# A change to a kernel

A Trainium2 kernel in raw Bass. Each change is traced through the code before it is run; then its result is given, and at the end why.

## The inputs

From the reference program:

~~~python
kernel_name = 'mk_decoder_preln_d2_seqx_r4_b738e9'
~~~

The reference program's inputs, by name, type and shape:

~~~text
x: float32 [8, 256, 512]
ctx_2048: float32 [8, 256, 512]
L0_attn_Wq: float32 [512, 512]
L0_attn_bq: float32 [512]
L0_attn_Wk: float32 [512, 512]
L0_attn_bk: float32 [512]
L0_attn_Wv: float32 [512, 512]
L0_attn_bv: float32 [512]
L0_attn_Wo: float32 [512, 512]
L0_attn_bo: float32 [512]
L0_xattn_ssm_kernel: float32 [32, 512]
L0_xattn_D: float32 [32]
L0_ffn_gate_w: float32 [1251, 512]
L0_ffn_gate_b: float32 [1251]
L0_ffn_vector_pool: float32 [1250, 33, 512]
L1_attn_Wq: float32 [512, 512]
L1_attn_Wk: float32 [512, 512]
L1_attn_Wv: float32 [512, 512]
L1_attn_Wo: float32 [512, 512]
L1_xattn_Wh: float32 [4, 128, 128]
L1_xattn_wg_w: float32 [512, 512]
L1_xattn_wo_w: float32 [512, 512]
L1_xattn_gn_gamma: float32 [512]
L1_xattn_gn_beta: float32 [512]
L1_ffn_Wg: float32 [512, 8]
L1_ffn_bg: float32 [8]
L1_ffn_We: float32 [512, 512]
L1_ffn_be: float32 [512]
~~~

## The kernel

This version passes the check below. Parts that the changes do not touch are left out, as marked.

~~~python
from contextlib import ExitStack
import concourse.bass as bass
from concourse import mybir
import numpy as np
P = 128
B, S, D = 8, 256, 512
TOK = B * S
TILES = TOK // P
TB = S // P
KC = D // P
H, HD = 16, 32
G = H // 4
# ... lines 13 to 22 left out
VCH = 417
# ... lines 24 to 42 left out
def split_product(nc, out, lhs, rhs, start, stop):
    nc.tensor.matmul(out, lhs[0], rhs[0], start=start, stop=False)
    nc.tensor.matmul(out, lhs[0], rhs[1], start=False, stop=False)
    return nc.tensor.matmul(out, lhs[1], rhs[0], start=False, stop=stop)
def attention(nc, first_layer, x_sb, big, ident, consts, t, wv, ld_v, alibi, padded, ahead):
# ... lines 48 to 50 left out
    with ExitStack() as ctx:
        def sb(name, shape, dt=F32):
            return ctx.enter_context(nc.sbuf_tensor(pre + name, shape, dt))
        def sem(name):
            return ctx.enter_context(nc.semaphore(pre + name))
        parts = ("wq", "wo") if A else ("wk", "wq", "wo")
        high = {n: sb(n + "_high", [P, KC, D], F32R) for n in parts}
        low = {n: sb(n + "_low", [P, KC, D], F32R) for n in parts}
# ... lines 59 to 63 left out
        xnT = sb("xnT", [P, KC, S])
# ... lines 65 to 103 left out
        xT_copied, q_copied, q_ready = sem("xT_copied"), sem("q_copied"), sem("q_ready")
# ... lines 105 to 108 left out
        pv_low, xT_low = sem("pv_low"), sem("xT_low")
        w_high = {n: sem(n + "_high") for n in parts}
        w_low = {n: sem(n + "_low") for n in parts}
# ... lines 112 to 121 left out
        def low_part(eng, n):
            for k in range(KC):
                eng.wait_ge(w_high[n], k + 1)
                eng.tensor_tensor(low[n][:, k], raw[n][:, k], high[n][:, k].bitcast(F32), ALU.subtract)\
                    .then_inc(w_low[n], 1)
# ... lines 127 to 161 left out
        def _(pool):
# ... lines 163 to 188 left out
            def kept_keys(b):
                wait_apart(pool, xT_copied, TB * (b + 1), passed_pool)
                nc.gpsimd.tensor_copy(xkT[:, :, 0:START], xnT[:, :, 0:START])
                nc.gpsimd.tensor_copy(xkT[:, :, START:], xnT[:, :, S - RECENT:]).then_inc(xk_ready, 1)
# ... lines 193 to 253 left out
        def _(dve):
# ... lines 255 to 264 left out
            def ln_apply(b, i, got, out, done):
                dve.wait_ge(got, b + 1)
                for t in range(TB):
                    last = nc.vector.tensor_scalar(out[:, t], xt(b, t), mv[:, i, t, 0:1], rstd[:, i, t:t + 1],
                                                   ALU.subtract, ALU.mult)
# ... lines 270 to 344 left out
            def v_copy(n, g):
                dve.wait_ge(pe_v, n + 1)
                c = slice(g * P, g * P + P)
# ... lines 348 to 353 left out
            def pv_low_part(n, g):
                dve.wait_ge(pv_copied, n + 1)
                nc.vector.tensor_tensor(oT_low[:, g], bank[0][:, 0:S], oT_high[:, g].bitcast(F32), ALU.subtract)\
                    .then_inc(pv_low, 1)
            def xT_low_part(b):
                for t in range(TB):
                    dve.wait_ge(xT_copied, TB * b + t + 1)
                    c = slice(t * P, (t + 1) * P)
                    nc.vector.tensor_tensor(xnT_low[:, :, c], bank[t][:].rearrange("p (k q) -> p k q", k=KC),
                                            xnT_high[:, :, c].bitcast(F32), ALU.subtract).then_inc(xT_low, 1)
# ... lines 364 to 453 left out
        def _(act):
            nc.scalar.preload_act_table(ACT.Exp)
            def xT_copy(b):
                for t in range(TB):
                    act.wait_ge(pe_xT, TB * b + t + 1)
                    c, src = slice(t * P, (t + 1) * P), bank[t][:].rearrange("p (k q) -> p k q", k=KC)
                    nc.scalar.activation(xnT_high[:, :, c], src, ACT.Copy)
                    nc.scalar.activation(xnT[:, :, c], src, ACT.Copy).then_inc(xT_copied, 1)
            def q_copy(n, g):
# ... lines 463 to 468 left out
                else:
                    nc.scalar.activation(qT[:, g], bank[0][:, 0:S], ACT.Copy, scale=float(HD) ** -0.5)\
                        .then_inc(q_copied, 1)
            def k_copy(n, g):
                act.wait_ge(pe_k, n + 1)
                for j in (2, 3):
                    last = nc.scalar.activation(kD[32 * j:32 * j + 32, g, j], bank[1][32 * j:32 * j + 32, 0:S],
                                                ACT.Copy)
                last.then_inc(k_act, 1)
            def k_copy_a(b):
                act.wait_ge(pe_k, b + 1)
                for j in (2, 3):
                    last = nc.scalar.activation(kD[32 * j:32 * j + 32, :, j],
                                                bank[1][32 * j:32 * j + 32, 0:4 * NKEY]
                                                .rearrange("p (g k) -> p g k", g=G), ACT.Copy)
# ... lines 484 to 498 left out
            def turn_copy(n):
                act.wait_ge(pe_t, n + 1)
                last = nc.scalar.activation(probT[:, 2:4], ps_t[:, 1].rearrange("p (j q) -> p j q", j=2), ACT.Copy)
                if not A:
                    last = nc.scalar.activation(probT1[:], bank[2][:].rearrange("p (j q) -> p j q", j=4), ACT.Copy)
                last.then_inc(pT_act, 1)
            def pv_copy(n, g):
                act.wait_ge(pe_pv, n + 1)
                nc.scalar.activation(oT_high[:, g], bank[0][:, 0:S], ACT.Copy).then_inc(pv_copied, 1)
            def oT_copy(b):
                for t in range(TB):
# ... lines 510 to 518 left out
                    nc.scalar.activation(dst, src, ACT.Copy).then_inc(oT_copied, 1)
            def high_part(n, loaded, count):
                act.wait_ge(loaded, count)
                for k in range(KC):
                    nc.scalar.activation(high[n][:, k], raw[n][:, k], ACT.Copy).then_inc(w_high[n], 1)
# ... lines 524 to 568 left out
        def _(pe):
# ... lines 570 to 576 left out
            def parts_of(n, k, c):
                return high[n][:, k, c], low[n][:, k, c]
            def project_q(n, g):
                c = slice(g * P, (g + 1) * P)
                for k in range(KC):
                    last = split_product(nc, bank[0][:, 0:S], parts_of("wq", k, c), (xnT_high[:, k], xnT_low[:, k]),
                                         k == 0, k == KC - 1)
                last.then_inc(pe_q, 1)
            def project_k(n, g):
                c = slice(g * P, (g + 1) * P)
                for k in range(KC):
                    last = split_product(nc, bank[1][:, 0:S], parts_of("wk", k, c), (xnT_high[:, k], xnT_low[:, k]),
# ... lines 589 to 600 left out
            def project_v(n, g):
                c = slice(g * P, (g + 1) * P)
                for t in range(1 if A else TB):
                    out = bank[1][0:NKEY, 0:P] if A else bank[1][:, t * P:(t + 1) * P]
                    for k in range(KC):
                        lhs = xkT[:, k] if A else xnT[:, k, t * P:(t + 1) * P]
# ... lines 607 to 631 left out
            def apply_probs(n, g):
                pe.wait_ge(pT_dve, n + 1)
                pe.wait_ge(pT_act, n + 1)
                for j in range(4):
                    c = slice(g * P + j * HD, g * P + (j + 1) * HD)
# ... lines 637 to 642 left out
            def project_out(b, t):
                for k in range(KC):
                    c = slice(t * P, (t + 1) * P)
                    last = split_product(nc, ps_t[:, t], (oT_high[:, k, c], oT_low[:, k, c]),
                                         parts_of("wo", k, slice(0, D)), k == 0, k == KC - 1)
# ... lines 648 to 650 left out
            turn_x(0, xn, normed, pe_xT, xT_copied)
            pe.wait_ge(ld_k, 16)
            pe.wait_ge(xT_copied, TB)
            pe.wait_ge(xT_low, TB)
# ... lines 655 to 658 left out
            for n in parts[:-1]:
                pe.wait_ge(w_low[n], KC)
# ... lines 661 to 675 left out
            pe.wait_ge(w_low["wo"], KC)
            def slot(b, g, first, last):
# ... lines 678 to 696 left out
                if g == 2 and not last:
                    pe.wait_ge(xT_copied, TB * (b + 2))
                    pe.wait_ge(xT_low, TB * (b + 2))
# ... lines 700 to 721 left out
                if g == 1:
# ... lines 723 to 725 left out
                    if not last:
                        pe.wait_ge(q_copied, pn + 1)
                        pe.wait_ge(v_copied, pn + 1)
                        turn_x(b + 1, xn, normed, pe_xT, xT_copied)
# ... lines 730 to 776 left out
def convolution(nc, big, t, toep, cext, toep_in, cext_in):
    with ExitStack() as ctx:
        def sb(name, shape, dt=F32):
            return ctx.enter_context(nc.sbuf_tensor("b_" + name, shape, dt))
        def sem(name):
            return ctx.enter_context(nc.semaphore("b_" + name))
# ... lines 783 to 785 left out
        ps = ctx.enter_context(nc.psum_tensor("b_ps", [P, 2, KC, 512], F32))
# ... lines 787 to 803 left out
            with sp.Fori(1, CH // 2) as m:
                for u in range(2):
                    head(2 * m + u, u, m)
        @block.gpsimd
        def _(pool):
            def pairs(h, u, m):
                pool.wait_ge(cext_in[u], 16 * (m + 1))
                wait(pool, conv, h - 1)
                c = cext[:, u]
                whole = bass.AP(c.tensor, c.offset, [list(c.ap[0]), list(c.ap[1]), [B, NDEL], [1, CW]])
                one = bass.AP(c.tensor, c.offset, [list(c.ap[0]), list(c.ap[1]), [0, NDEL], [1, CW]])
                nc.gpsimd.tensor_tensor(pair[:, u], whole, one, ALU.mult).then_inc(paired, 1)
            def wrap(h, u):
                pool.wait_ge(multiplied, h + 1)
                low = prod[:, u, :, 0:4, 0:4 * B]
                nc.gpsimd.tensor_tensor(low, low, prod[:, u, :, 4:8, CW:CEXT * B], ALU.add).then_inc(wrapped, 1)
            for h in range(2):
                pairs(h, h, 0)
            with pool.Fori(0, CH // 2 - 1) as m:
                for u in range(2):
                    pairs(2 * m + u + 2, u, m + 1)
                    wrap(2 * m + u, u)
            for h in range(CH - 2, CH):
                wrap(h, h % 2)
        @block.scalar
        def _(act):
            def head(h, u, m):
                wait(act, multiplied, h - 1)
                nc.scalar.activation(qx[:, u, :, 0:CW], big[:, :, bass.ds(h * CW, CW)], ACT.Copy)
                nc.scalar.activation(qx[:, u, :, CW:], big[:, :, bass.ds(h * CW, 3 * B)], ACT.Copy)\
                    .then_inc(extended, 1)
            loop(act, head)
        @block.tensor
        def _(pe):
            def head(h, u, m):
                pe.wait_ge(toep_in[u], 16 * (m + 1))
                pe.wait_ge(paired, h + 1)
                wait(pe, multiplied, h - 1)
                for lb in range(KC):
                    for mb in range(lb + 1):
                        last = nc.tensor.matmul(ps[:, u, lb, 0:NDEL * CW], toep[:, u, (lb - mb) * P:(lb - mb + 1) * P],
                                                pair[:, u, mb].rearrange("p d c -> p (d c)"),
                                                start=(mb == 0), stop=(mb == lb))
                last.then_inc(conv, 1)
            loop(pe, head)
        @block.vector
        def _(dve):
            for u in range(2):
                nc.vector.memset(prod[:, u, :, 4:8, 0:4 * B], 0.0).then_inc(zeroed, 1)
                nc.vector.memset(prod[:, u, :, 4:8, CW:], 0.0).then_inc(zeroed, 1)
            dve.wait_ge(zeroed, 4)
            def multiply(h, u):
                dve.wait_ge(conv, h + 1)
                dve.wait_ge(extended, h + 1)
                wait(dve, reduced, h - 1)
                y = ps[:, u, :, 0:NDEL * CW].rearrange("p k (d c) -> p k d c", d=NDEL)
                q, f = qx[:, u], prod[:, u]
                qs, fs = list(q.ap[1]), list(f.ap[1])
                one = bass.AP(q.tensor, q.offset, [list(q.ap[0]), qs, [0, NDEL], [1, CW]])
                to = bass.AP(f.tensor, f.offset + 3 * CEXT * B, [list(f.ap[0]), fs, [CEXT * B + B, NDEL], [1, CW]])
                nc.vector.tensor_tensor(to, y, one, ALU.mult)
                other = bass.AP(q.tensor, q.offset + B, [list(q.ap[0]), qs, [B, 3], [1, CW]])
                nc.vector.tensor_tensor(f[:, :, 0:3, 0:CW], y[:, :, 1:4], other, ALU.mult)\
                    .then_inc(multiplied, 1)
            def reduce(h, u):
                wait_apart(dve, wrapped, h + 1, passed)
                nc.vector.tensor_reduce(big[:, :, bass.ds(h * CW, CW)],
                                        prod[:, u, :, :, 0:CW].rearrange("p k r c -> p k c r"),
                                        AX.X, ALU.add).then_inc(reduced, 1)
            def head(h, u, m):
                multiply(h, u)
                if not (isinstance(h, int) and h == 0):
                    reduce(h - 1, 1 - u)
            loop(dve, head)
            reduce(CH - 1, 1)
def router(nc, x_sb, big, ident, t, alibi, gathered, ahead):
    R = 4
    NG = 3 * VCH
    with ExitStack() as ctx:
        def sb(name, shape, dt=F32):
# ... lines 884 to 896 stand in the diff
        st, mv = sb("st", [P, 2, 6]), sb("mv", [P, 2, 2])
        ve, rstd, mhalf = sb("ve", [P, 2]), sb("rstd", [P, 2]), sb("mhalf", [P, 1])
        ps = ctx.enter_context(nc.psum_tensor("c_ps", [P, 2, 3, 512], F32))
        ps_y = ctx.enter_context(nc.psum_tensor("c_ps_y", [P, 512], F32))
        ps_x = ctx.enter_context(nc.psum_tensor("c_ps_x", [P, 512], F32))
# ... lines 902 to 908 stand in the diff
        def loop(eng, body):
            M = TILES // R
            for u in range(R):
                body(u, u, 0, True, False)
            with eng.Fori(1, M - 1) as m:
                for u in range(R):
                    body(R * m + u, u, m, False, False)
            for u in range(R):
                body(R * (M - 1) + u, u, M - 1, False, True)
        def x_tile(n):
            return x_sb[:, bass.ds(n * D, D)]
# ... lines 920 to 926 stand in the diff
            sp.dma_start(slope[:], t["slope"]).then_inc(rel_in, 16)
            ahead(sp)
        @block.scalar
        def _(act):
            def cut(n, u, m):
                wait(act, pe_y, n - 1)
                b = m * (R // TB) + u // TB
                src = big[:].rearrange("p k (q b) -> p k q b", b=B)[:, :, (u % TB) * P:(u % TB + 1) * P, bass.ds(b, 1)]
                nc.scalar.activation(yT[:, u % 2].rearrange("p k (q one) -> p k q one", one=1), src, ACT.Copy)\
                    .then_inc(y_cut, 1)
# ... lines 937 to 947 stand in the diff
                    turned(n + 1, (u + 1) % R)
                if not (last and u >= R - 3):
                    cut(n + 3, (u + 3) % R, m + (u + 3) // R)
            loop(act, tile)
        @block.tensor
        def _(pe):
            def turn_y(n, u):
                pe.wait_ge(y_cut, n + 1)
                wait(pe, added, n)
                for k in range(KC):
                    last = nc.tensor.transpose(ps_y[:, k * P:(k + 1) * P], yT[:, u % 2, k], ident[:])
                last.then_inc(pe_y, 1)
            def turn_x(n, u):
                pe.wait_ge(normed, n + 1)
                wait(pe, xT_copied, n)
                for k in range(KC):
                    last = nc.tensor.transpose(ps_x[:, k * P:(k + 1) * P], xn[:, u, k * P:(k + 1) * P], ident[:])
                last.then_inc(pe_x, 1)
# ... lines 966 to 979 stand in the diff
                scores(n, u, (0, 1))
                if not (last and u >= R - 1):
                    turn_x(n + 1, (u + 1) % R)
                scores(n, u, (2,))
                if not (last and u >= R - 2):
                    turn_y(n + 2, (u + 2) % R)
            loop(pe, tile)
        @block.gpsimd
        def _(pool):
            def rstd_of(n, u):
                wait_apart(pool, aggr, n + 1, passed_pool)
                nc.gpsimd.tensor_scalar(ve[:, u % 2:u % 2 + 1], mv[:, u % 2, 1:2], LN_EPS, None, ALU.add)\
                    .then_inc(lnvar, 1)
                pool.wait_ge(lnvar, n + 1)
                nc.gpsimd.tensor_tensor(rstd[:, u % 2:u % 2 + 1], ve[:, u % 2:u % 2 + 1], mhalf[:], ALU.pow)\
                    .then_inc(lnrstd, 1)
            def gather(n, u):
                wait_apart(pool, found, n + 1, passed_pool)
                wait_apart(pool, pe_x, n + 1, passed_pool)
                nc.gpsimd.indirect_dma_start(
                    xn[:, u], None, t["pool"], bass.IndirectOffsetOnAxis(ap=ix[:, u, 0:1], axis=0),
                    bounds_check=NV - 1, oob_is_err=False).then_inc(gathered[u], 16)
# ... lines 1002 to 1007 stand in the diff
            rstd_of(1, 1)
            def tile(n, u, m, first, last):
                if not (first and u == 0):
                    add(n - 1, (u - 1) % R, m if u else m - 1)
                if not (last and u >= R - 2):
                    rstd_of(n + 2, (u + 2) % R)
                gather(n, u)
                if first:
                    pool.wait_ge(rel_in, 32)
                    h = slice(4 * u, 4 * u + 4)
                    nc.gpsimd.tensor_tensor(
                        alibi[:, h], rel[:].rearrange("p (one k) -> p one k", one=1).broadcast_to([P, 4, 2 * P]),
                        slope[:, h].rearrange("p (h one) -> p h one", one=1).broadcast_to([P, 4, 2 * P]),
                        ALU.mult).then_inc(setup, 1)
            loop(pool, tile)
            add(TILES - 1, R - 1, TILES // R - 1)
        @block.vector
        def _(dve):
            def norm_stats(n, u):
                dve.wait_ge(pe_y, n + 1)
                nc.vector.tensor_tensor(x_tile(n), x_tile(n), ps_y[:], ALU.add).then_inc(added, 1)
                wait_apart(dve, added, n + 1, passed)
                nc.vector.bn_stats(st[:, u % 2], x_tile(n)).then_inc(stats, 1)
                wait_apart(dve, stats, n + 1, passed)
                nc.vector.bn_aggr(mv[:, u % 2], st[:, u % 2]).then_inc(aggr, 1)
            def norm(n, u):
                dve.wait_ge(lnrstd, n + 1)
                wait(dve, chosen, n - R + 1)
                nc.vector.tensor_scalar(xn[:, u], x_tile(n), mv[:, u % 2, 0:1], rstd[:, u % 2:u % 2 + 1],
                                        ALU.subtract, ALU.mult).then_inc(normed, 1)
            def bias(n, u):
                dve.wait_ge(scored, n + 1)
                s = sc[:, u % 2]
                nc.vector.tensor_tensor(s.rearrange("p (c g) -> p c g", c=3), ps[:, u % 2, :, 0:VCH],
                                        gb[:].rearrange("p (c g) -> p c g", c=3), ALU.add).then_inc(biased, 1)
            def largest(n, u):
                wait_apart(dve, biased, n + 1, passed)
                nc.vector.max(top[:, u % 2], sc[:, u % 2]).then_inc(maxed, 1)
# ... lines 1046 to 1060 stand in the diff
            loop(dve, tile)
def load_head(eng, t, h, cT, decay, done):
    eng.dma_start(cT, t["ctxT"][h]).then_inc(done, 16)
    eng.dma_start(decay, t["decay"][h]).then_inc(done, 16)
def retention(nc, big, t, o_sb, ahead):
    CHUNK = 512
    NCH = TOK // CHUNK
    with ExitStack() as ctx:
        def sb(name, shape, dt=F32):
            return ctx.enter_context(nc.sbuf_tensor("e_" + name, shape, dt))
        def sem(name):
            return ctx.enter_context(nc.semaphore("e_" + name))
        wh = sb("wh", [P, RH, RD])
        wh_in = sem("wh_in")
        cT = sb("cT", [P, 2, TOK])
        decay = sb("decay", [P, 2, TB, S])
        in_ = [sem("in0"), sem("in1")]
        qT = sb("q_high", [P, TOK], F32R), sb("q_low", [P, TOK], F32R)
        kT = sb("k_high", [P, TOK], F32R), sb("k_low", [P, TOK], F32R)
        v = sb("v_high", [P, TILES, RD], F32R), sb("v_low", [P, TILES, RD], F32R)
        raw, a = sb("raw", [P, TB, S]), sb("a", [P, TB, S])
        aT = sb("a_high", [P, TB, S], F32R), sb("a_low", [P, TB, S], F32R)
        ps_p = [ctx.enter_context(nc.psum_tensor(f"e_ps_p{i}", [P, CHUNK], F32)) for i in range(3)]
        ps_v = [ctx.enter_context(nc.psum_tensor(f"e_ps_v{i}", [P, CHUNK], F32)) for i in range(2)]
        ps_s = ctx.enter_context(nc.psum_tensor("e_ps_s", [P, TB, S], F32))
        ps_o = [ctx.enter_context(nc.psum_tensor(f"e_ps_o{i}", [P, CHUNK], F32)) for i in range(2)]
        pe_p, pe_v, pe_s, pe_o = sem("pe_p"), sem("pe_v"), sem("pe_s"), sem("pe_o")
        p_copied, v_copied = sem("p_copied"), sem("v_copied")
        p_high, v_high, a_high, a_low = (sem(n + "_done") for n in ("p_high", "v_high", "a_high", "a_low"))
        decayed, negated, clamped, o_copied = sem("decayed"), sem("negated"), sem("clamped"), sem("o_copied")
        block = ctx.enter_context(nc.Block())
        def loop(eng, body):
            for h in range(RH):
                body(h, h % 2, h // 2, h == 0, h == RH - 1)
        @block.sync
        def _(sp):
            sp.dma_start(wh[:], t["wh"]).then_inc(wh_in, 16)
            for h in range(2):
                load_head(sp, t, h, cT[:, h], decay[:, h], in_[h])
            ahead(sp)
            for h in range(2, RH):
                sp.wait_ge(pe_v, NCH * (h - 1))
                sp.wait_ge(decayed, h - 1)
                load_head(sp, t, h, cT[:, h % 2], decay[:, h % 2], in_[h % 2])
        @block.tensor
        def _(pe):
            mm = nc.tensor.matmul
            def project(j, h, src):
                wait(pe, p_copied, j - 2)
                mm(ps_p[j % 3][:], wh[:, h], src, start=True, stop=True).then_inc(pe_p, 1)
            def queries(h):
                for c in range(NCH):
                    project(2 * NCH * h + c, h, big[:, h, c * CHUNK:(c + 1) * CHUNK])
            def keys(h, u):
                pe.wait_ge(in_[u], 32 * (h // 2 + 1))
                for c in range(NCH):
                    project(2 * NCH * h + NCH + c, h, cT[:, u, c * CHUNK:(c + 1) * CHUNK])
            def values(h, u):
                for c in range(NCH):
                    wait(pe, v_copied, NCH * h + c - 1)
                    for i in range(4):
                        last = mm(ps_v[c % 2][:, i * P:(i + 1) * P], cT[:, u, (4 * c + i) * P:(4 * c + i + 1) * P],
                                  wh[:, h], start=True, stop=True)
                    last.then_inc(pe_v, 1)
            def scores(h):
                pe.wait_ge(p_copied, 2 * NCH * (h + 1))
                wait(pe, decayed, h)
                for tt in range(TB):
                    for b in range(B):
                        c, q = slice(b * S + tt * P, b * S + (tt + 1) * P), slice(b * S, (b + 1) * S)
                        last = split_product(nc, ps_s[:, tt], [k[:, c] for k in kT], [x[:, q] for x in qT],
                                             b == 0, b == B - 1)
                last.then_inc(pe_s, 1)
            def outputs(h):
                pe.wait_ge(a_low, h + 1)
                pe.wait_ge(v_copied, NCH * (h + 1))
                for ss in range(TB):
                    for half in range(2):
                        wait(pe, o_copied, NCH * h + 2 * ss + half - 1)
                        vs = [x[:].rearrange("p (b t) e -> p b t e", t=TB) for x in v]
                        for tt in range(TB):
                            last = split_product(nc, ps_o[half][:], [x[:, tt, ss * P:(ss + 1) * P] for x in aT],
# ... lines 1143 to 1160 left out
        def _(act):
            def head(h, u, m, first, last):
                def chunk(i, high):
# ... lines 1164 to 1166 left out
                    nc.scalar.activation(high[:, c * CHUNK:(c + 1) * CHUNK], ps_p[i % 3][:], ACT.Copy)\
# ... lines 1168 to 1174 left out
                for c in range(NCH):
                    act.wait_ge(pe_v, NCH * h + c + 1)
                    wait(act, pe_o, NCH * h)
                    nc.scalar.activation(v[0][:, 4 * c:4 * c + 4], ps_v[c % 2][:].rearrange("p (t e) -> p t e", t=4),
                                         ACT.Copy).then_inc(v_high, 1)
            def scores(h):
                act.wait_ge(clamped, h + 1)
                wait(act, pe_o, NCH * h)
                nc.scalar.activation(aT[0][:], a[:], ACT.Copy).then_inc(a_high, 1)
# ... lines 1184 to 1186 left out
        def _(dve):
# ... lines 1188 to 1194 left out
            def low(out, whole, high, ready, count, done):
                dve.wait_ge(ready, count)
                nc.vector.tensor_tensor(out, whole, high.bitcast(F32), ALU.subtract).then_inc(done, 1)
            def head(h, u, m, first, last):
                def chunk(i, parts):
                    s = slice(i % NCH * CHUNK, (i % NCH + 1) * CHUNK)
                    low(parts[1][:, s], ps_p[i % 3][:], parts[0][:, s], p_high, i + 1, p_copied)
# ... lines 1202 to 1205 left out
                for c in range(NCH):
                    if c == 2 and not first:
                        low(aT[1][:], a[:], aT[0][:], a_high, h, a_low)
# ... lines 1209 to 1211 left out
                for c in range(NCH):
                    s = slice(4 * c, 4 * c + 4)
                    low(v[1][:, s], ps_v[c % 2][:].rearrange("p (t e) -> p t e", t=4), v[0][:, s], v_high,
# ... lines 1215 to 1225 left out
            low(aT[1][:], a[:], aT[0][:], a_high, RH, a_low)
            outputs(RH - 1)
def mixing(nc, x_sb, big, ident, o_sb, weights, ld, logitT, xn_rows, ahead):
    with ExitStack() as ctx:
        def sb(name, shape, dt=F32):
            return ctx.enter_context(nc.sbuf_tensor("f_" + name, shape, dt))
        def sem(name):
            return ctx.enter_context(nc.semaphore("f_" + name))
        wgate, wout, gamma, beta, wr, br = weights
        on = sb("on", [P, 2, D])
# ... lines 1236 to 1244 left out
        ps = [ctx.enter_context(nc.psum_tensor(f"f_ps{i}", [P, 512], F32)) for i in range(5)]
        ps_y, ps_w, ps_o, ps_x, ps_l = ps
# ... lines 1247 to 1249 left out
        pe_y, pe_w, pe_o, pe_x, pe_l = (sem(n) for n in ("pe_y", "pe_w", "pe_o", "pe_x", "pe_l"))
        w_high, w_low, gated_high, gated_low = (sem(n) for n in ("w_high", "w_low", "gated_high", "gated_low"))
        relued, scaled, gated, added = sem("relued"), sem("scaled"), sem("gated"), sem("added")
        xT_copied, l_copied, passed, passed_pool = (sem(n) for n in ("xT_copied", "l_copied", "passed",
# ... lines 1254 to 1294 left out
        def _(dve):
# ... lines 1296 to 1299 left out
            def apply(src, n, u, i, out, ready, done):
                dve.wait_ge(ready, n + 1)
                nc.vector.tensor_scalar(out[:, u], tile_of(src, n), mv[:, i, u, 0:1], rstd[:, i, u:u + 1],
                                        ALU.subtract, ALU.mult).then_inc(done, 1)
# ... lines 1304 to 1312 left out
            def norm_x(n, u, m):
# ... lines 1314 to 1317 left out
                wait(dve, pe_x, n - 1)
                wait(dve, stored[u], 16 * m)
                apply(x_sb, n, u, 1, xf, xrstd, xnormed)
            def gate_low(n, u):
                dve.wait_ge(gated_high, n + 1)
                nc.vector.tensor_tensor(wy_low[:, u], wy[:, u], wy_high[:, u].bitcast(F32), ALU.subtract)\
# ... lines 1324 to 1326 left out
            for k in range(KC):
                dve.wait_ge(w_high, k + 1)
                nc.vector.tensor_tensor(wout_low[:, k], wout[:, k], wout_high[:, k].bitcast(F32),
                                        ALU.subtract).then_inc(w_low, 1)
# ... lines 1331 to 1341 left out
        def _(act):
# ... lines 1343 to 1353 left out
            def turned(n, u):
                act.wait_ge(pe_x, n + 1)
                wait(act, pe_l, n - 1)
                nc.scalar.activation(xfT[:, u], ps_x[:].rearrange("p (k q) -> p k q", k=KC), ACT.Copy)\
                    .then_inc(xT_copied, 1)
# ... lines 1359 to 1362 left out
            def gate_high(n, u):
                act.wait_ge(gated, n + 1)
                wait(act, pe_o, n - 1)
                nc.scalar.activation(wy_high[:, u], wy[:, u], ACT.Copy).then_inc(gated_high, 1)
            for k in range(KC):
                nc.scalar.activation(wout_high[:, k], wout[:, k], ACT.Copy).then_inc(w_high, 1)
# ... lines 1369 to 1381 left out
        def _(pe):
# ... lines 1383 to 1395 left out
            def project(n, u):
                pe.wait_ge(gated_low, n + 1)
                wait(pe, added, n)
                for k in range(KC):
                    last = split_product(nc, ps_o[:], (wy_high[:, u, k], wy_low[:, u, k]),
                                         (wout_high[:, k], wout_low[:, k]), k == 0, k == KC - 1)
                last.then_inc(pe_o, 1)
            def turn_x(n, u):
                pe.wait_ge(xnormed, n + 1)
                wait(pe, xT_copied, n)
                for k in range(KC):
                    last = tr(ps_x[:, k * P:(k + 1) * P], xf[:, u, k * P:(k + 1) * P], ident[:])
                last.then_inc(pe_x, 1)
            def logits(n, u):
                pe.wait_ge(xT_copied, n + 1)
# ... lines 1411 to 1415 left out
            pe.wait_ge(w_low, KC)
# ... lines 1417 to 1428 left out
def experts(nc, x_sb, ident, weights, ld, logitT, xn_rows, order_rows, out):
    R = 4
    with ExitStack() as ctx:
        def sb(name, shape, dt=F32):
            return ctx.enter_context(nc.sbuf_tensor("g_" + name, shape, dt))
        def sem(name):
            return ctx.enter_context(nc.semaphore("g_" + name))
        before, later, iota, ids, we, be = weights
# ... lines 1437 to 1449 left out
        ps = [ctx.enter_context(nc.psum_tensor(f"g_ps{i}", [P, 512], F32)) for i in range(8)]
        ps_l, ps_r, ps_t, ps_d = ps[0], ps[1], ps[2], ps[3]
        ps_x, ps_e = ps[4:6], ps[6:8]
# ... lines 1453 to 1455 left out
        pe_x, xT_high, xT_copied, pe_e = sem("pe_x"), sem("xT_high"), sem("xT_copied"), sem("pe_e")
        w_high, w_low = sem("w_high"), sem("w_low")
# ... lines 1458 to 1478 left out
        def _(pe):
# ... lines 1480 to 1492 left out
            def turn(n, u, m):
                pe.wait_ge(fetched[u], 16 * (m + 1))
                wait(pe, xT_copied, n - 1)
                for k in range(KC):
                    last = tr(ps_x[u % 2][:, k * P:(k + 1) * P], xs[:, u, k * P:(k + 1) * P], ident[:])
                last.then_inc(pe_x, 1)
            pe.wait_ge(w_low, KC)
            def expert(n, u):
                pe.wait_ge(xT_copied, n + 1)
                wait(pe, biased, n - 1)
                for k in range(KC):
                    last = split_product(nc, ps_e[u % 2][:], (xsT_high[:, u % 2, k], xsT_low[:, u % 2, k]),
# ... lines 1505 to 1513 left out
        def _(act):
# ... lines 1515 to 1517 left out
            for k in range(KC):
                nc.scalar.activation(we_high[:, k], we[:, k], ACT.Copy).then_inc(w_high, 1)
            def tile(n, u, m):
                act.wait_ge(pe_x, n + 1)
                wait(act, pe_e, n - 1)
                nc.scalar.activation(xsT_high[:, u % 2], ps_x[u % 2][:].rearrange("p (k q) -> p k q", k=KC),
                                     ACT.Copy).then_inc(xT_high, 1)
            loop(act, tile)
        @block.gpsimd
        def _(pool):
# ... lines 1528 to 1532 left out
            for n in range(TILES):
                wait(pool, fetched[n % R], 16 * (n // R))
                wait(pool, pe_x, n - R + 1)
# ... lines 1536 to 1539 left out
        def _(dve):
# ... lines 1541 to 1552 left out
            step(V.tensor_tensor(lg[:], lp, wide(m1), ALU.subtract))
# ... lines 1554 to 1571 left out
            for k in range(KC):
                dve.wait_ge(w_high, k + 1)
                V.tensor_tensor(we_low[:, k], we[:, k], we_high[:, k].bitcast(F32), ALU.subtract)\
                    .then_inc(w_low, 1)
            dve.wait_ge(pe_s, 4)
            step(V.tensor_copy(order[:], ps_d[:, 0:TILES]))
            def low(n, u):
                dve.wait_ge(xT_high, n + 1)
                V.tensor_tensor(xsT_low[:, u % 2], ps_x[u % 2][:].rearrange("p (k q) -> p k q", k=KC),
                                xsT_high[:, u % 2].bitcast(F32), ALU.subtract).then_inc(xT_copied, 1)
# ... lines 1582 to 1588 left out
            def tile(n, u, m):
                low(n, u)
# ... lines 1591 to 1603 left out
def layers(nc, t, out):
    with ExitStack() as ctx:
        def sb(name, shape, dt=F32):
            return ctx.enter_context(nc.sbuf_tensor(name, shape, dt))
# ... lines 1608 to 1611 left out
        def semaphore(name):
            return ctx.enter_context(nc.semaphore(name))
# ... lines 1614 to 1685 left out
def laid_out(inputs):
# ... lines 1687 to 1701 left out
    a["gate_w"], a["gate_b"] = chunks(f("L0_ffn_gate_w").T), f("L0_ffn_gate_b")
# ... lines 1703 to 1751 left out
~~~

## The check

Each version is built for the chip and then run in the instruction-level simulator with its race detector on. The run must end, and the outputs must be finite and agree with the reference within bounds. A version can fail by a data race, a semaphore race, a deadlock, NaN or inf, wrong values, a read of memory that it has not written, or a refusal by the build. The simulator fills memory that was never written with NaN and refuses most reads of bytes that still belong to an earlier tile.

## Change 1, to the kernel above

~~~diff
--- before.py
+++ after.py
@@ -884,13 +884,14 @@
             return ctx.enter_context(nc.sbuf_tensor("c_" + name, shape, dt))
         def sem(name):
             return ctx.enter_context(nc.semaphore("c_" + name))
-        wg = sb("wg", [P, KC, NG])
+        wg = sb("wg", [P, KC, NG + 1])
+        wg_high, wg_low = sb("wg_high", [P, KC, NG + 1], F32R), sb("wg_low", [P, KC, NG + 1], F32R)
         gb = sb("gb", [P, NG])
         rel = sb("rel", [P, 2 * P])
         slope = sb("slope", [P, H])
         yT = sb("yT", [P, 2, KC, P])
         xn = sb("xn", [P, R, D])
-        xnT = sb("xnT", [P, 2, KC, P])
+        xT_high, xT_low = sb("xT_high", [P, 2, KC, P], F32R), sb("xT_low", [P, 2, KC, P], F32R)
         sc = sb("sc", [P, 2, NG])
         top = sb("top", [P, 2, 8])
         ix = sb("ix", [P, R, 8], U32)
@@ -902,7 +903,8 @@
         wg_in, gb_in, rel_in = sem("wg_in"), sem("gb_in"), sem("rel_in")
         y_cut, pe_y, added = sem("y_cut"), sem("pe_y"), sem("added")
         stats, aggr, lnvar, lnrstd, normed = sem("stats"), sem("aggr"), sem("lnvar"), sem("lnrstd"), sem("normed")
-        pe_x, xT_copied, scored = sem("pe_x"), sem("xT_copied"), sem("scored")
+        pe_x, high_copied, xT_copied, scored = sem("pe_x"), sem("high_copied"), sem("xT_copied"), sem("scored")
+        w_high, w_low, w_padded = sem("w_high"), sem("w_low"), sem("w_padded")
         biased, maxed, found, chosen = sem("biased"), sem("maxed"), sem("found"), sem("chosen")
         setup, passed, passed_pool = sem("setup"), sem("passed"), sem("passed_pool")
         block = ctx.enter_context(nc.Block())
@@ -920,7 +922,7 @@
         @block.sync
         def _(sp):
             for k in range(KC):
-                sp.dma_start(wg[:, k], t["gate_w"][:, k]).then_inc(wg_in, 16)
+                sp.dma_start(wg[:, k, 0:NG], t["gate_w"][:, k]).then_inc(wg_in, 16)
             sp.dma_start(gb[:], t["gate_b"].rearrange("(one g) -> one g", one=1).broadcast_to([P, NG]))\
                 .then_inc(gb_in, 16)
             sp.dma_start(rel[:], t["rel"]).then_inc(rel_in, 16)
@@ -937,11 +939,18 @@
             def turned(n, u):
                 act.wait_ge(pe_x, n + 1)
                 wait(act, scored, n - 1)
-                nc.scalar.activation(xnT[:, u % 2], ps_x[:].rearrange("p (k q) -> p k q", k=KC), ACT.Copy)\
-                    .then_inc(xT_copied, 1)
+                nc.scalar.activation(xT_high[:, u % 2], ps_x[:].rearrange("p (k q) -> p k q", k=KC), ACT.Copy)\
+                    .then_inc(high_copied, 1)
+            def weights_high(k):
+                act.wait_ge(wg_in, 16 * (k + 1))
+                nc.scalar.activation(wg_high[:, k], wg[:, k], ACT.Copy).then_inc(w_high, 1)
             cut(0, 0, 0)
             cut(1, 1, 0)
+            act.wait_ge(w_padded, 1)
+            weights_high(0)
             turned(0, 0)
+            for k in range(1, KC):
+                weights_high(k)
             cut(2, 2, 0)
             def tile(n, u, m, first, last):
                 if not (last and u >= R - 1):
@@ -966,14 +975,15 @@
             def scores(n, u, chunks):
                 for c in chunks:
                     for k in range(KC):
-                        last = nc.tensor.matmul(ps[:, u % 2, c, 0:VCH], xnT[:, u % 2, k],
-                                                wg[:, k, c * VCH:(c + 1) * VCH], start=(k == 0), stop=(k == KC - 1))
+                        cols = slice(c * VCH, (c + 1) * VCH + 1)
+                        last = split_product(nc, ps[:, u % 2, c, 0:VCH + 1], (xT_high[:, u % 2, k], xT_low[:, u % 2, k]),
+                                             (wg_high[:, k, cols], wg_low[:, k, cols]), k == 0, k == KC - 1)
                 if 2 in chunks:
                     last.then_inc(scored, 1)
             turn_y(0, 0)
             turn_y(1, 1)
             turn_x(0, 0)
-            pe.wait_ge(wg_in, 16 * KC)
+            pe.wait_ge(w_low, KC)
             def tile(n, u, m, first, last):
                 pe.wait_ge(xT_copied, n + 1)
                 wait(pe, biased, n - 1)
@@ -1002,6 +1012,7 @@
             def add(n, u, m):
                 pool.wait_ge(gathered[u], 16 * (m + 1))
                 nc.gpsimd.tensor_tensor(x_tile(n), x_tile(n), xn[:, u], ALU.add).then_inc(chosen, 1)
+            nc.gpsimd.memset(wg[:, :, NG:NG + 1], 0.0).then_inc(w_padded, 1)
             nc.gpsimd.memset(mhalf[:], -0.5).then_inc(setup, 1)
             pool.wait_ge(setup, 1)
             rstd_of(0, 0)
@@ -1046,15 +1057,26 @@
             def place(n, u):
                 wait_apart(dve, maxed, n + 1, passed)
                 nc.vector.max_index(ix[:, u], top[:, u % 2], sc[:, u % 2]).then_inc(found, 1)
+            def low(n, u):
+                dve.wait_ge(high_copied, n + 1)
+                nc.vector.tensor_tensor(xT_low[:, u % 2], ps_x[:].rearrange("p (k q) -> p k q", k=KC),
+                                        xT_high[:, u % 2].bitcast(F32), ALU.subtract).then_inc(xT_copied, 1)
             for n in range(2):
                 norm_stats(n, n)
                 norm(n, n)
+            low(0, 0)
+            for k in range(KC):
+                dve.wait_ge(w_high, k + 1)
+                nc.vector.tensor_tensor(wg_low[:, k], wg[:, k], wg_high[:, k].bitcast(F32), ALU.subtract)\
+                    .then_inc(w_low, 1)
             dve.wait_ge(gb_in, 16)
             def tile(n, u, m, first, last):
                 bias(n, u)
                 if not (last and u >= R - 2):
                     norm_stats(n + 2, (u + 2) % R)
                 largest(n, u)
+                if not (last and u >= R - 1):
+                    low(n + 1, (u + 1) % R)
                 if not (last and u >= R - 2):
                     norm(n + 2, (u + 2) % R)
                 place(n, u)
~~~

### Trace

1. The diff, hunk by hunk.
 - Buffers: `wg` grows from `[P, 4, 1251]` to `[P, 4, 1252]`. `wg_high` and `wg_low` are new, in F32R. `xnT` becomes `xT_high` and `xT_low`, each `[P, 2, 4, 128]` F32R.
 - Semaphores: `high_copied`, `w_high`, `w_low` and `w_padded` are new. `xT_copied` stays, with a new incrementer.
 - Sync: the four weight DMAs now write `wg[:, k, 0:NG]`, still on the single `wg_in`.
 - Scalar: `turned` writes `xT_high` and increments `high_copied`. `weights_high(k)` waits `wg_in >= 16 * (k + 1)` and writes `wg_high[:, k]`. The prologue is reordered around these.
 - Tensor: `scores` uses `split_product` on 418 columns of `ps`. The wait on `wg_in` becomes `w_low >= 4`.
 - Pool: a memset of `wg[:, :, 1251:1252]` increments `w_padded`.
 - Vector: `low(n, u)` is new, with a four-trip loop for `wg_low` and a `low(n + 1)` call in `tile`.

2. Shapes. Chunk c takes columns c*417 to (c+1)*417+1: 0:418, 417:835, 834:1252. The last ends exactly at NG + 1 = 1252. The output is 418 fp32 = 1672 bytes in a 2048-byte bank, and `bias` still reads `0:VCH`. The extra column of chunks 0 and 1 is a real weight whose product is never read; that of chunk 2 is the zero pad. No index leaves its buffer.

3. Accumulation. For each c and k there are three matmuls. `start` holds only on the first at k = 0 and `stop` on the last at k = 3. Each chunk owns its own bank in `ps[:, u % 2, c]`, so no group clears the bits of another. `turn_x(n + 1)` between chunks 1 and 2 writes `ps_x`, another bank. This is sound.

4. Does every element of `wg_high` and `wg_low` have a writer before the tensor queue reads it? Scalar writes all 1252 columns per k. Vector waits `w_high >= k + 1` and then writes `wg_low[:, k]`. PE waits `w_low >= 4`. The pad column comes from Pool; scalar waits `w_padded >= 1` before `weights_high(0)`, and Vector inherits that order through `w_high`. The DMA and the memset touch disjoint bytes (0:1251 against 1251). The pad is covered.

5. Slot reuse of `xT_high`. `turned(n)` waits `scored` at n - 1, so for n = 2 slot 0 is overwritten only after the scores of tile 0. `low(2)` waits `high_copied >= 3`, which lies behind that same wait, so `xT_low` slot 0 is guarded too. PE waits `xT_copied >= n + 1`, now incremented by Vector after both halves exist.

6. Could scalar and Vector meet PE, or each other, on the `ps_x` bank? Scalar reads it first; `low` waits `high_copied >= n + 1`; `turn_x(n + 1)` waits `xT_copied` at n + 1, after the Vector read. The three accesses form a chain. `gather` waits `pe_x`, which is unchanged. In `low`, one input is PSUM and one SBUF, so the one-PSUM-input rule holds.

7. Deadlock, at start. Vector runs stats and norm of tiles 0 and 1, then `low(0, 0)` awaits `high_copied` 1. Scalar runs `cut(0)` and `cut(1)`, takes `w_padded` 1 (Pool's memset precedes everything shown after it there), then `weights_high(0)`, then `turned(0)` awaits `pe_x` 1. PE needs `y_cut` 2, `added` 1 and `normed` 1, all produced before Vector's `low`. No cycle.
 Middle trip n = 5: `bias(5)` needs `scored` 6. PE's `turn_x(6)` inside that tile needs `normed` 7, given in Vector tile 4, and `xT_copied` 6, given by `low(5)` in Vector tile 4. `norm_stats(7)` needs `pe_y` 8 from `turn_y(7)`, which needs `y_cut` 8 from scalar tile 4. `low(6)` needs `high_copied` 7 from `turned(6)`, which needs `pe_x` 7 and `scored` 5. All are met.
 Last, n = 15: `low(16)` is skipped by `last and u >= R - 1`, matching `turned` and `turn_x`. Counts end at 16 each.

8. Space. `wg_high` and `wg_low` add 2 × 4 × 1252 × 4 = 40064 bytes, `wg` 16, and the transposed pair 4096. Router buffers shown come to roughly 95 KiB, with `x_sb` and `big` 32 KiB each by their indexing and `alibi` 16 KiB. The remaining outer allocations are left out, so a total cannot be formed, and nothing printed shows an overflow.

9. What does `wg_in >= 16 * (k + 1)` prove? The sync queue issues the four DMAs back to back:
 `for k in range(KC): sp.dma_start(wg[:, k, 0:NG], t["gate_w"][:, k]).then_inc(wg_in, 16)`
 Nothing is waited between them, so all four can be in flight on one semaphore. The old PE wait was `16 * KC` = 64, the sum of all increments, satisfied only when every DMA had landed. The new waits are 16, 32, 48 and 64.
 The page "DMA: Bandwidth & Descriptors" in the Trainium skill states that completion is not FIFO per issuing engine, and that with two DMAs in flight on one semaphore an intermediate threshold can pass on increments of the later one while the earlier is not fully landed. So 16 can be met by increments of the k = 1, 2 or 3 transfers, and `weights_high(0)` then reads `wg[:, 0]` unlanded. The same holds at 32 and 48; only 64 is sound.

10. Does another line close step 9? `w_padded` comes from a Pool memset and says nothing about DMA. `cut(0)` and `cut(1)` wait on nothing of `wg_in`. The sync queue has no wait between the transfers. Other in-flight loads here either wait for a full sum (`rel_in` 32 for two) or keep one semaphore per slot (`gathered[u]`, `in_[u]`). The wait stays open.

11. Weighing. Values, banks, slots and order among engines trace clean. The fault is the partial-count wait on `wg_in`: different unordered increments can meet the threshold of 16, whatever the schedule happens to be. The unordered read of `wg[:, 0]` follows from that wait, so the ambiguous wait is met first. The forecast is a semaphore race at scalar's first `wg_in` wait, with a data race on `wg` as the next most likely label.

Verdict before the run: it fails with a semaphore race (chance of passing: 10 in 100).

### Result

The version failed with a semaphore race.

~~~text
SemaphoreRace: Activation (I-2102) waits for semaphore $185 c_wg_in >= 16, which can be met by SP (I-2088) (incremented it to 16) and also by SP (I-2091) (incremented it to 64): on hardware the wait may pass after either.
~~~

## Trying a fix

Step 9 found this fault. In the message, the scalar wait I-2102 on `c_wg_in` >= 16 is `weights_high(0)`; SP's I-2088 brings the count to 16, and I-2091 brings it to 64. A repair must make each wait cover all `KC` increments; no other printed partial count has the slip.

~~~diff
--- before.py
+++ after.py
@@ -943,5 +943,5 @@
                     .then_inc(high_copied, 1)
             def weights_high(k):
-                act.wait_ge(wg_in, 16 * (k + 1))
+                act.wait_ge(wg_in, 16 * KC)
                 nc.scalar.activation(wg_high[:, k], wg[:, k], ACT.Copy).then_inc(w_high, 1)
             cut(0, 0, 0)
~~~

Four DMAs add 16 each, so 64 needs every increment and no subset can meet it. All of `wg[:, :, 0:NG]` has then landed before the first `weights_high`, and Vector inherits that order through `w_high`. The sync queue waits on nothing before these loads, so no cycle appears, and no buffer grows. What remains is a fault that the first message hid, most likely in the odd column starts of the F32R operands or in the values. Chance of passing: 87 in 100.

The patched version passed the check.

The pass confirms that waiting for 64 cures the fault; the patched version was not run on a chip. The patch adds more order than needed: `weights_high(0)` now waits for all four slices, so its overlap with the later loads is given up. A semaphore per slice, in `sem("wg_in")`, the `dma_start` line and this wait, would keep it. So a repair need not make each wait cover all `KC` increments, as the try says it must; it is enough that each wait proves the slice that is read.

## Why change 1 failed

The rule that decides the case comes from the message and from the Trainium skill's page "DMA: Bandwidth & Descriptors": DMAs in flight together on one semaphore can fill each other's count, so only the full sum proves any one of them. Before the change, `pe.wait_ge(wg_in, 16 * KC)` protected the reads of `wg`. That page reports stale reads on trn2 from this pattern, so the fault can give wrong data on a chip too; this kernel was not run on one.

The trace in hindsight. The forecast was right, and by the right cause. Step 9 decided it, and step 10 rightly found no other line that orders the transfers.

The pass of the patched version, which keeps the 418-column products, the pad memset, the `low` chain and the prologue order, bears out for the checker what steps 2 to 7 hold, and settles the space total that step 8 left open because outer allocations are left out. The data race on `wg` that step 11 ranks next follows from the same wait; the patched version does not have it.

To carry over. When a change replaces one wait for the full sum of several in-flight DMAs by waits for partial sums, check that each transfer has its own semaphore, or that a later one is issued only after a wait for the earlier one's full count, since issue order on one queue does not fix which transfer supplies an intermediate count.
